# A change to a kernel

A Trainium2 kernel in raw Bass. Each change is traced through the code before it is run; then its result is given, and at the end why.

## The inputs

From the reference program:

~~~python
kernel_name = 'mk_gnn_resnorm_d4_gnn_r32_f1be43'
~~~

The reference program's inputs, by name, type and shape:

~~~text
x: float32 [3125, 128]
src: int32 [50000]
dst: int32 [50000]
edge_attr_128: float32 [50000, 128]
edge_weight: float32 [50000]
L0_gnn_globals_g: float32 [1, 128]
L0_gnn_W_e_k: float32 [128, 128]
L0_gnn_W_e_b: float32 [128]
L0_gnn_eps: float32 [1, 1]
L0_gnn_W1: float32 [256, 512]
L0_gnn_b1: float32 [512]
L0_gnn_W2: float32 [512, 128]
L0_gnn_b2: float32 [128]
L1_gnn_W_self0: float32 [128, 128]
L1_gnn_W_neigh0: float32 [128, 128]
L1_gnn_b0: float32 [128]
L1_gnn_W_self1: float32 [128, 128]
L1_gnn_W_neigh1: float32 [128, 128]
L1_gnn_b1: float32 [128]
L2_gnn_W: float32 [128, 128]
L2_gnn_gamma: float32 [128]
L2_gnn_beta: float32 [128]
L3_gnn_Wq: float32 [8, 128, 16]
L3_gnn_bq: float32 [8, 16]
L3_gnn_Wk: float32 [8, 128, 16]
L3_gnn_bk: float32 [8, 16]
L3_gnn_Wv: float32 [8, 128, 16]
L3_gnn_bv: float32 [8, 16]
L3_gnn_We: float32 [8, 16]
L3_gnn_Wskip: float32 [8, 128, 16]
L3_gnn_bskip: float32 [8, 16]
L3_gnn_Wo: float32 [128, 128]
L3_gnn_bo: float32 [128]
L3_gnn_gamma: float32 [128]
L3_gnn_beta: float32 [128]
~~~

## The kernel

This version passes the check below. Parts that the changes do not touch are left out, as marked.

~~~python
import concourse.bass as bass
from concourse import mybir
from contextlib import ExitStack
F32 = mybir.dt.float32
I32 = mybir.dt.int32
U32 = mybir.dt.uint32
BF16 = mybir.dt.bfloat16
ALU = mybir.AluOpType
ACT = mybir.ActivationFunctionType
AX = mybir.AxisListType
P = 128
D = 128
N, E = 3125, 50000
NT = -(-N // P)
NP = NT * P
TB = 7
NB = 56
ET = TB * NB
EP = ET * P
BW = TB * P
TK = 4
TP = ET // TK
H, HD = 8, 16
QW = D + H
MW = D + 2 * H
RW = MW + H
# ... lines 27 to 35 stand in the diff
    for step in range(head * slots):
        for lag, do in sections:
            if step >= lag:
                do(step - lag, (step - lag) % slots, (step - lag) // slots)
    with eng.Fori(head, count // slots) as i:
        for k in range(slots):
            for lag, do in sections:
                do(i * slots + (k - lag), (k - lag) % slots, i + (k - lag) // slots)
    for step in range(count, count + deepest):
        for lag, do in sections:
            if step - lag < count:
                do(step - lag, (step - lag) % slots, (step - lag) // slots)
class Products:
    def __init__(self, sem, stage, slots, names):
        self.slots = slots
        self.of = {name: sem(f"{stage}_{name}") for name in (names + " held").split()}
    def credit(self, eng):
        for s in self.of.values():
            eng.sem_inc(s, self.slots)
    def __getitem__(self, name):
        return self.of[name]
    def ready(self, eng, name, n):
        eng.wait_ge(self.of[name], n + (1 + self.slots))
    def hold(self, eng):
        eng.sem_inc(self.of["held"], 1)
    def free(self, eng, name, n, slots=None):
        eng.wait_ge(self.of[name], n + (1 + self.slots - (slots or self.slots)))
def gnn_kernel(nc, xp, srccol, dstcol, dstflat, dsthead, lasthead, headtail, wcol, edgesT, wmat, wrow, wbc, gvec, out):
    ctx = ExitStack()
    with ctx:
        def sb(name, shape, dt=F32):
            return ctx.enter_context(nc.sbuf_tensor(name, shape, dt))
        stage_sems = []
        gathered = [nc.alloc_semaphore(f"gathered{s}") for s in range(KS)]
        before = [0] * KS
        def wait_rows(eng, s, r, copies=1):
            eng.wait_ge(gathered[s], (r + 1) * (16 * copies) + before[s])
        def count_rows(slots, items, copies=1):
# ... lines 74 to 76 left out
        def sem(name):
            stage_sems.append(nc.alloc_semaphore(name))
            return stage_sems[-1]
# ... lines 80 to 93 left out
        q_table = dram("q_table", [NP, QW])
        q_starts = dram("q_starts", [EP + NP, QW])
        sums_att = dram("sums_att", [EP + P, RW])
# ... lines 97 to 107 stand in the diff
        tri = sb("tri", [P, P])
        iota_hi = sb("iota_hi", [P, NT])
        src_i = sb("src_i", [P, ET], I32)
        dst_i = sb("dst_i", [P, ET], I32)
# ... lines 112 to 123 left out
        c1 = sb("c1", [P, 4])
        rowmask = sb("rowmask", [P, NT])
        def flat_rows(table, n, width=BW):
            return table[bass.ds(n * width, width), :].rearrange("(t p) f -> p t f", p=P)
        def prepare():
            with ExitStack() as st:
                loaded, made, done, stored = sem("prep_loaded"), sem("prep_made"), sem("prep_done"), sem("prep_stored")
# ... lines 131 to 133 left out
                ht = st.enter_context(nc.sbuf_tensor("prep_ht", [TP, TK, 5], I32))
# ... lines 135 to 205 left out
                def ring(name, shape, dt=F32, slots=ES):
                    return [st.enter_context(nc.sbuf_tensor(f"e0_{name}{s}", shape, dt)) for s in range(slots)]
# ... lines 208 to 220 left out
                def as_tiles(ps):
                    return ps[:, 0:BW].rearrange("p (t f) -> p t f", f=P)
# ... lines 223 to 296 left out
                            nc.vector.tensor_copy(idx[s][:, :], src_i[:, bass.ds(n * TB, TB)].bitcast(U32)).then_inc(c["idx"], 1)
# ... lines 298 to 300 left out
                            mask_tile(dve, mask[s], drow[s], n).then_inc(c["mask"], 1)
# ... lines 302 to 330 left out
                def ring(name, shape, dt=F32, slots=ES):
                    return [st.enter_context(nc.sbuf_tensor(f"{stage}_{name}{s}", shape, dt)) for s in range(slots)]
# ... lines 333 to 343 left out
                def as_tiles(ps):
                    return ps[:, 0:BW].rearrange("p (t f) -> p t f", f=P)
# ... lines 346 to 413 left out
                            nc.vector.tensor_copy(idx[s][:, :], src_i[:, bass.ds(n * TB, TB)].bitcast(U32)).then_inc(c["idx"], 1)
# ... lines 415 to 417 left out
                            mask_tile(dve, mask[s], drow[s], n).then_inc(c["mask"], 1)
# ... lines 419 to 430 left out
        def degrees(stage, deg, with_rows):
            with ExitStack() as st:
                def tmp(name, dt=F32):
                    return st.enter_context(nc.sbuf_tensor(f"{stage}_{name}", [P, NT], dt))
# ... lines 435 to 483 left out
        def tile_of(buf, n):
            return buf[:, bass.ds(n, 1), :].rearrange("p j f -> p (j f)")
        def nodes_layer0():
# ... lines 487 to 493 stand in the diff
                hT, hid, res = ring("hT", [P, P]), ring("hid", [P, 4, P]), ring("res", [P, D])
                stat, mv, std = ring("stat", [P, 6]), ring("mv", [P, 2]), ring("std", [P, 2])
                ps = [st.enter_context(nc.psum_tensor(f"n0_ps{s}", [P, 512], F32)) for s in range(3)]
                with nc.Block() as block:
                    @block.sync
                    def _(sp):
                        c.credit(sp)
                        sp.dma_start(tail[:, :, :], tails(sums[0], D)).then_inc(tails_in, 16)
                        def store(n, s, r):
                            c.ready(sp, "norm", n)
# ... lines 504 to 517 left out
                    def _(pe):
                        pe.wait_ge(tails_in, 16)
                        def agg(n, s, r):
# ... lines 521 to 523 left out
                            nc.tensor.matmul(ps[0][:, 0:P], g[s][:, :], ident[:, :], start=True, stop=False)
                            for k in range(TK):
                                last = nc.tensor.matmul(ps[0][:, 0:P], tail[:, k, :], z[s][:, k, :], start=False, stop=(k == TK - 1))
                            last.then_inc(c["agg"], 1)
# ... lines 528 to 538 stand in the diff
                                last = nc.tensor.matmul(ps[2][:, 0:D], hid[s][:, k, :], wm[:, W_2 + k, :], start=False, stop=(k == 3))
                            last.then_inc(c["mm2"], 1)
                        pipelined(pe, NT, NS, [(0, agg), (1, up), (2, down)])
                    @block.scalar
                    def _(act):
                        def move(n, s, r):
                            c.ready(act, "agg", n)
                            c.free(act, "mm1", n)
                            nc.scalar.activation(hT[s][:, :], ps[0][:, 0:P], ACT.Copy).then_inc(c["ht"], 1)
                        def root(n, s, r):
# ... lines 549 to 555 stand in the diff
                            c.free(dve, "h", n)
                            nc.vector.tensor_copy(idx[s][:, :], col(end_row, n)).then_inc(c["idx"], 1)
                            c.free(dve, "agg", n)
                            pick(dve, z[s], n).then_inc(c["z"], 1)
                        def own(n, s, r):
                            wait_rows(dve, s, r)
                            dve.scalar_tensor_tensor(g[s][:, :], tile_of(x_now, n), one_eps[:, :], g[s][:, :], ALU.mult, ALU.add).then_inc(c["h"], 1)
# ... lines 563 to 569 stand in the diff
                            c.ready(dve, "mm2", n)
                            c.free(dve, "norm", n)
                            dve.tensor_tensor(res[s][:, :], ps[2][:, 0:D], tile_of(x_now, n), ALU.add).then_inc(c["res"], 1)
                            c.ready(dve, "res", n)
                            dve.bn_stats(stat[s][:, :], res[s][:, :]).then_inc(c["stat"], 1)
# ... lines 575 to 577 left out
                        def norm(n, s, r):
# ... lines 579 to 581 left out
                            dve.tensor_scalar(tile_of(x_now, n), res[s][:, :], mv[s][:, 0:1], std[s][:, 1:2], ALU.subtract, ALU.mult).then_inc(c["norm"], 1)
                        pipelined(dve, NT, NS, [(0, index), (1, own), (5, norm), (3, relu), (4, residual)])
            count_rows(NS, NT)
        def nodes_sage(stage, table, target, x_in, w_self, w_neigh, bias, final):
            with ExitStack() as st:
                def ring(name, shape, dt=F32, slots=NS):
                    return [st.enter_context(nc.sbuf_tensor(f"{stage}_{name}{s}", shape, dt)) for s in range(slots)]
                c = Products(sem, stage, NS, "idx z xs dg zt a tr at mm h sq root inv res stat var std rstd norm scaled scl_free")
                tails_in, stored = sem(f"{stage}_tails"), [sem(f"{stage}_stored{s}") for s in range(NS)]
                tail = ring("tail", [TP, TK, D], slots=1)[0]
                idx, g, z = ring("idx", [P, 1], U32), ring("g", [P, D]), ring("z", [TP, TK, P])
                xs, dg, aT = ring("xs", [P, D]), ring("dg", [P, P]), ring("aT", [P, 2, P])
                h, res, sq = ring("h", [P, D]), ring("res", [P, D]), ring("sq", [P, D])
                stat, mv, std, nrm = ring("stat", [P, 6]), ring("mv", [P, 2]), ring("std", [P, 2]), ring("nrm", [P, 3])
                scl = ring("scl", [P, D])
                ps = [st.enter_context(nc.psum_tensor(f"{stage}_ps{s}", [P, 512], F32)) for s in range(3)]
                with nc.Block() as block:
                    @block.sync
                    def _(sp):
                        c.credit(sp)
                        sp.dma_start(tail[:, :, :], tails(table, D)).then_inc(tails_in, 16)
                        def store(n, s, r):
# ... lines 604 to 606 left out
                        def retire(n, s, r):
# ... lines 608 to 634 left out
                            nc.tensor.matmul(ps[1][:, P:2 * P], xs[s][:, :], ident[:, :], start=True, stop=True).then_inc(c["tr"], 1)
# ... lines 636 to 640 left out
                            nc.tensor.matmul(ps[2][:, 0:D], aT[s][:, 1, :], wm[:, w_self, :], start=False, stop=True).then_inc(c["mm"], 1)
                        pipelined(pe, NT, NS, [(0, earlier), (1, turn), (2, product)])
                    @block.scalar
                    def _(act):
                        def own(n, s, r):
                            c.free(act, "tr", n)
                            nc.scalar.activation(xs[s][:, :], tile_of(x_in, n), ACT.Copy).then_inc(c["xs"], 1)
                        def move(n, s, r):
# ... lines 649 to 651 left out
                        def relu(n, s, r):
                            c.ready(act, "mm", n)
                            if final:
                                c.free(act, "res", n)
                            nc.scalar.activation(h[s][:, :] if final else tile_of(h_now, n), ps[2][:, 0:D], ACT.Relu).then_inc(c["h"], 1)
                        def square(n, s, r):
# ... lines 658 to 660 left out
                        def length(n, s, r):
                            c.ready(act, "sq", n)
                            c.free(act, "inv", n)
                            nc.scalar.activation(nrm[s][:, 1:2], nrm[s][:, 0:1], ACT.Sqrt).then_inc(c["root"], 1)
                        def root(n, s, r):
# ... lines 666 to 673 stand in the diff
                            c.free(dve, "a", n)
                            nc.vector.tensor_copy(idx[s][:, :], col(end_row, n)).then_inc(c["idx"], 1)
# ... lines 676 to 685 left out
                            dve.tensor_scalar(nrm[s][:, 2:3], nrm[s][:, 1:2], 1e-12, None, ALU.max).then_inc(c["stat"], 1)
# ... lines 687 to 690 left out
                            dve.scalar_tensor_tensor(res[s][:, :], h[s][:, :], nrm[s][:, 1:2], tile_of(x_now, n), ALU.mult, ALU.add).then_inc(c["res"], 1)
# ... lines 692 to 696 left out
                        def norm(n, s, r):
# ... lines 698 to 700 left out
                            dve.tensor_scalar(tile_of(x_now, n), res[s][:, :], mv[s][:, 0:1], std[s][:, 1:2], ALU.subtract, ALU.mult).then_inc(c["norm"], 1)
                            c.ready(dve, "norm", n)
                            c.free(dve, "scl_free", n)
                            dve.tensor_scalar(scl[s][:, :], tile_of(x_now, n), col(rs_out, n), None, ALU.mult).then_inc(c["scaled"], 1)
                        pipelined(dve, NT, NS, [(0, index), (1, whole)] + ([(5, norm), (4, residual)] if final else []))
            count_rows(NS, NT)
        def nodes_gcn():
            with ExitStack() as st:
                def ring(name, shape, dt=F32, slots=NS):
                    return [st.enter_context(nc.sbuf_tensor(f"n2_{name}{s}", shape, dt)) for s in range(slots)]
# ... lines 711 to 713 left out
                idx, g, z, aT = ring("idx", [P, 1], U32), ring("g", [P, D]), ring("z", [TP, TK, P]), ring("aT", [P, P])
# ... lines 715 to 741 left out
                            nc.tensor.matmul(ps[1][:, 0:P], g[s][:, :], ident[:, :], start=True, stop=True).then_inc(c["tr"], 1)
# ... lines 743 to 745 left out
                            nc.tensor.matmul(ps[2][:, 0:D], aT[s][:, :], wm[:, W_L2, :], start=True, stop=True).then_inc(c["mm"], 1)
# ... lines 747 to 758 left out
                            nc.vector.tensor_copy(idx[s][:, :], col(end_row, n)).then_inc(c["idx"], 1)
# ... lines 760 to 800 left out
        def batch_norm():
            with ExitStack() as st:
                k = Steps("bn")
                sq = st.enter_context(nc.sbuf_tensor("bn_sq", [P, NT, D], F32))
# ... lines 805 to 859 left out
        def project():
            with ExitStack() as st:
                def ring(name, shape, dt=F32, slots=NS):
                    return [st.enter_context(nc.sbuf_tensor(f"n3_{name}{s}", shape, dt)) for s in range(slots)]
                c = Products(sem, "n3", NS, "idx xs tr at mm q kv skip qe qw rows_free")
                stored = [sem(f"n3_stored{s}") for s in range(NS)]
                first_in, first_u, first_out = sem("n3_first_in"), sem("n3_first_u"), sem("n3_first_out")
                idx, xs, xT = ring("idx", [P, 1], U32), ring("xs", [P, D]), ring("xT", [P, P])
                q, kv, prod = ring("q", [P, QW]), ring("kv", [P, 2 * D]), ring("prod", [P, D])
# ... lines 869 to 875 stand in the diff
                        c.credit(sp)
                        with nc.allow_non_contiguous_dma(reason="five numbers per edge tile"):
                            sp.dma_start(firsts[:, :], headtail[:, :, 4]).then_inc(first_in, 16)
                        def store(n, s, r):
# ... lines 880 to 883 left out
                            c.hold(sp)
                            sp.dma_start(q_table[bass.ds(n * P, P), :], q[s][:, :]).then_inc(stored[s], 16)
                        def retire(n, s, r):
                            sp.wait_ge(stored[s], (r + 1) * 32)
# ... lines 888 to 894 stand in the diff
                        sp.wait_ge(first_out, 16)
                    @block.gpsimd
# ... lines 897 to 909 left out
                    @block.tensor
                    def _(pe):
# ... lines 912 to 923 stand in the diff
                        def own(n, s, r):
                            c.free(act, "tr", n)
                            nc.scalar.activation(xs[s][:, :], tile_of(x_now, n), ACT.Copy).then_inc(c["xs"], 1)
# ... lines 927 to 984 stand in the diff
                    return a.rearrange("p (t h) -> p t h", h=H)
                with nc.Block() as block:
                    @block.sync
                    def _(sp):
                        c.credit(sp)
                        def load(n, s, r):
                            c.free(sp, "mask", n, 2)
# ... lines 992 to 998 stand in the diff
                            c.hold(sp)
                            sp.dma_start(dh[s][:, :], dsthead[bass.ds(n * HR, HR), :]).then_inc(landed[s], 16)
                        pipelined(sp, NB, KS, [(0, load)])
                        for s in range(KS):
                            sp.wait_ge(stored[s], NB // KS * 16)
                    @block.gpsimd
                    def _(pool):
                        def gather(n, s, r):
# ... lines 1007 to 1009 left out
                            for t in range(TB):
                                pool.indirect_dma_start(kv[s][:, t, :], None, kv_table[:, :],
                                                        bass.IndirectOffsetOnAxis(ap=idx[s][:, t:t + 1], axis=0)).then_inc(gathered[s], 16)
                        pipelined(pool, NB, KS, [(0, gather)])
                    @block.tensor
                    def _(pe):
                        def fill(n, s, r):
# ... lines 1017 to 1029 stand in the diff
                            c.hold(pe)
                            nc.tensor.transpose(ps_a[0:HR, 0:P], al[s][:, :], ident[:, :]).then_inc(c["at"], 1)
                        def back(n, s, r):
                            c.ready(pe, "bs", n)
                            c.free(pe, "dif", n, 1)
                            c.free(pe, "m", n, 1)
                            c.hold(pe)
                            nc.tensor.transpose(ps_m[:, 0:HR], bs[s][:, :], ident[0:HR, 0:HR]).then_inc(c["mt"], 1)
                        def total(n, s, r):
                            c.ready(pe, "exv", n)
# ... lines 1040 to 1066 stand in the diff
                        pipelined(act, NB, KS, [(0, exp), (1, evac), (1, store)], head=2)
                    @block.vector
# ... lines 1069 to 1079 stand in the diff
                            dve.tensor_tensor(dif[s][:, :], al[s][:, :], ps_m[:, 0:HR], ALU.subtract).then_inc(c["dif"], 1)
                            row_free(dve, s, r)
                            dve.tensor_copy(row[s][:, :, MW:RW], heads(ps_m[:, 0:HR])).then_inc(c["m"], 1)
                        def maxima(n, s, r):
                            c.ready(dve, "at", n)
                            c.ready(dve, "brk2", n)
                            dve.tensor_tensor_scan(fs[s][:, :], brk[s][:, 0:P], ps_a[0:HR, 0:P], -BIG, ALU.add, ALU.max).then_inc(c["fs"], 1)
                            c.ready(dve, "fs", n)
                            c.free(dve, "mt", n, ES)
                            dve.tensor_tensor_scan(bs[s][:, ::-1], brk[s][:, P:0:-1], fs[s][:, ::-1], -BIG, ALU.add, ALU.max).then_inc(c["bs"], 1)
                        def index(n, s, r):
# ... lines 1091 to 1097 stand in the diff
                            c.ready(dve, "brk", n)
                            dve.tensor_scalar(brk[s][:, :], brk[s][:, :], -BIG, None, ALU.mult).then_inc(c["brk2"], 1)
                        def scores(n, s, r):
# ... lines 1101 to 1115 stand in the diff
                def tmp(name, shape, dt=F32):
                    return st.enter_context(nc.sbuf_tensor(f"j_{name}", shape, dt))
                loaded, dv, pe_s, ac, masked = sem("j_loaded"), sem("j_dve"), sem("j_pe"), sem("j_act"), sem("j_masked")
                tail, head = tmp("tail", [TP, TK, RW]), tmp("head", [TP, TK, H])
                ht, lastrow = tmp("ht", [TP, TK, 5], I32), tmp("lastrow", [H, ET + 2], I32)
                same, twice, both, lastf = (tmp(k, [TP, TK]) for k in "same twice both lastf".split())
                mm, dif, sc = tmp("mm", [TP, TK, H]), tmp("dif", [TP, 2, TK, H]), tmp("sc", [TP, 2, TK, H])
                brk, fs, bs = tmp("brk", [H, ET + 1]), tmp("fs", [H, ET]), tmp("bs", [H, ET])
# ... lines 1124 to 1182 left out
        def nodes_attention(scaled, att):
            with ExitStack() as st:
                def ring(name, shape, dt=F32, slots=NS):
                    return [st.enter_context(nc.sbuf_tensor(f"n4_{name}{s}", shape, dt)) for s in range(slots)]
# ... lines 1187 to 1193 stand in the diff
                        c.credit(sp)
                    @block.gpsimd
                    def _(pool):
                        def gather(n, s, r):
# ... lines 1198 to 1200 left out
                            pool.indirect_dma_start(g[s][:, :], None, sums_att[:, :],
                                                    bass.IndirectOffsetOnAxis(ap=idx[s][:, :], axis=0)).then_inc(gathered[s], 16)
                        pipelined(pool, NT, NS, [(0, gather)])
                    @block.tensor
# ... lines 1205 to 1213 stand in the diff
                    def _(dve):
                        def index(n, s, r):
                            c.free(dve, "sum", n)
                            nc.vector.tensor_copy(idx[s][:, :], col(end_row, n)).then_inc(c["idx"], 1)
                            c.free(dve, "zt", n)
# ... lines 1219 to 1227 stand in the diff
                                              en[s][:, :].unsqueeze(2).broadcast_to([P, H, HD]), ALU.mult).then_inc(c["t1"], 1)
                            dve.tensor_tensor(g[s][:, D:MW].rearrange("p (a h) -> p a h", h=H), g[s][:, D:MW].rearrange("p (a h) -> p a h", h=H),
# ... lines 1230 to 1236 stand in the diff
            with ExitStack() as st:
                scaled = st.enter_context(nc.sbuf_tensor("scaled", [TP, TK, SW], F32))
                att = st.enter_context(nc.sbuf_tensor("att", [P, NT, MW], F32))
                join_tails(scaled)
                nodes_attention(scaled, att)
                finish(att)
        def finish(att):
            with ExitStack() as st:
                k = Steps("fin")
                c = Products(sem, "fo", NS, "xs tr at mm res")
                sq = st.enter_context(nc.sbuf_tensor("fin_sq", [P, NT, D], F32))
                small = st.enter_context(nc.sbuf_tensor("fin_small", [P, 3, NT], F32))
                den = st.enter_context(nc.sbuf_tensor("fin_den", [P, NT, H], F32))
                xs = [st.enter_context(nc.sbuf_tensor(f"fin_xs{s}", [P, D], F32)) for s in range(NS)]
                xT = [st.enter_context(nc.sbuf_tensor(f"fin_xT{s}", [P, P], F32)) for s in range(NS)]
                ps = [st.enter_context(nc.psum_tensor(f"fin_ps{s}", [P, 512], F32)) for s in range(2)]
                dv, ac, stored = k.sem["dve"], k.sem["act"], k.sem["dma"]
                with nc.Block() as block:
# ... lines 1255 to 1267 left out
                            nc.tensor.matmul(ps[0][:, 0:P], xs[s][:, :], ident[:, :], start=True, stop=True).then_inc(c["tr"], 1)
# ... lines 1269 to 1272 left out
                            nc.tensor.matmul(ps[1][:, 0:D], xT[s][:, :], wm[:, W_O, :], start=False, stop=True).then_inc(c["mm"], 1)
                        pipelined(pe, NT, NS, [(0, turn), (1, product)])
                    @block.scalar
                    def _(act):
                        act.wait_ge(dv, 6)
                        def own(n, s, r):
                            c.free(act, "tr", n)
                            nc.scalar.activation(xs[s][:, :], tile_of(h_now, n), ACT.Copy).then_inc(c["xs"], 1)
# ... lines 1281 to 1304 left out
                            dve.tensor_tensor(tile_of(h_now, n), ps[1][:, 0:D], tile_of(x_now, n), ALU.add).then_inc(c["res"], 1)
# ... lines 1306 to 1335 left out
def kernel(**inputs):
# ... lines 1337 to 1357 left out
    first, last = dst[0::P], dst[P - 1::P]
    after = [np.append(v[1:], np.int32(-1)) for v in (first, last)]
# ... lines 1360 to 1362 left out
    dsthead = np.repeat(window.reshape(ET, 1, P + 2), H, 1).reshape(ET * H, P + 2)
    lastrow = np.full((ET + 2,), -1, np.int32)
    lastrow[1:ET + 1] = last
    mats = cut(a["L0_gnn_W_e_k"]) + cut(a["L0_gnn_W1"]) + cut(a["L0_gnn_W2"])
# ... lines 1367 to 1374 stand in the diff
    given = {
        "xp": x, "srccol": per_partition(src), "dstcol": per_partition(dst), "dstflat": flat, "dsthead": dsthead,
        "lasthead": np.broadcast_to(lastrow, (H, ET + 2)), "headtail": headtail, "wcol": per_partition(wts),
# ... lines 1378 to 1388 left out
~~~

## The check

Each version is built for the chip and then run in the instruction-level simulator with its race detector on. The run must end, and the outputs must be finite and agree with the reference within bounds. A version can fail by a data race, a semaphore race, a deadlock, NaN or inf, wrong values, a read of memory that it has not written, or a refusal by the build. The simulator fills memory that was never written with NaN and refuses most reads of bytes that still belong to an earlier tile. The race detector takes semaphore waits and drains, with what follows from them, as order. Queue order serves between TensorE's matmuls and transposes, except in the row-tile case below; on another engine it does not order a compute instruction's write after an earlier compute instruction's read, whatever the distance. It also counts as data races, when nothing orders them, two engines on one PSUM bank and 32-partition quadrant, reads included; two matmuls from different row tiles of one tiling mode into one bank and quadrant; and two Pool instructions in which different Q7 cores both read or both write the same 16 partitions, the cores being counted from each operand's start partition. A wait on an engine's compute instruction covers its earlier compute instructions. Most reads of SBUF or PSUM bytes last written under another tensor's name are refused, padding included.

## Change 1, to the kernel above

~~~diff
--- before.py
+++ after.py
@@ -27,9 +27,13 @@
 SW = MW + H + 1
 ES = 4
 KS = 8
+RS = 2
+BANK = 512
+PT = BANK // MW
+TM = TB // PT * PT
 NS = 5
 BIG = 1.0e30
-assert NB % KS == 0 and KS % ES == 0 and NT % NS == 0 and EP >= E and ET == TK * TP
+assert TM == TB - 1 and NB % KS == 0 and KS % ES == 0 and NT % NS == 0 and EP >= E and ET == TK * TP
 def pipelined(eng, count, slots, sections, head=1):
     deepest = max(lag for lag, _ in sections)
     assert deepest <= slots and count % slots == 0
@@ -97,11 +101,11 @@
         x_now = sb("x_now", [P, NT, D])
         h_now = sb("h_now", [P, NT, D])
         wm = sb("wm", [P, 23, D])
-        wr = sb("wr", [1, 8, D])
-        bc = sb("bc", [P, 7, D])
+        wr = sb("wr", [1, 4, D])
+        bc = sb("bc", [P, 11, D])
         W_E, W_1, W_1G, W_2, W_S0, W_N0, W_S1, W_N1, W_L2, W_Q, W_O = 0, 1, 5, 9, 13, 14, 15, 16, 17, 18, 22
-        R_B2, R_S0, R_S1, R_Q, R_O = 0, 1, 2, 3, 7
-        B_EB, B_G2, B_B2, B_WE, B_G3, B_B3, B_B1 = range(7)
+        R_B2, R_S0, R_S1, R_O = range(4)
+        B_EB, B_G2, B_B2, B_WE, B_G3, B_B3, B_B1, B_Q = range(8)
         ident = sb("ident", [P, P])
         ones = sb("ones", [P, P])
         iota = sb("iota", [P, P])
@@ -487,7 +491,7 @@
             with ExitStack() as st:
                 def ring(name, shape, dt=F32, slots=NS):
                     return [st.enter_context(nc.sbuf_tensor(f"n0_{name}{s}", shape, dt)) for s in range(slots)]
-                c = Products(sem, "n0", NS, "idx z h agg ht mm1 hid mm2 res stat var std rstd norm")
+                c = Products(sem, "n0", NS, "idx z h agg ht mm1 hid hid2 mm2 res stat var std rstd norm")
                 tails_in, stored = sem("n0_tails"), sem("n0_stored")
                 tail = ring("tail", [TP, TK, D], slots=1)[0]
                 idx, g, z = ring("idx", [P, 1], U32), ring("g", [P, D]), ring("z", [TP, TK, P])
@@ -528,11 +532,13 @@
                         def up(n, s, r):
                             c.ready(pe, "ht", n)
                             c.free(pe, "hid", n, 1)
+                            c.free(pe, "hid2", n, 1)
                             for k in range(4):
                                 last = nc.tensor.matmul(ps[1][:, k * P:(k + 1) * P], wm[:, W_1 + k, :], hT[s][:, :], start=True, stop=True)
                             last.then_inc(c["mm1"], 1)
                         def down(n, s, r):
                             c.ready(pe, "hid", n)
+                            c.ready(pe, "hid2", n)
                             c.free(pe, "res", n, 1)
                             nc.tensor.matmul(ps[2][:, 0:D], ones[0:1, :], wr[:, R_B2, :], start=True, stop=False)
                             for k in range(4):
@@ -549,7 +555,13 @@
                             c.ready(act, "var", n)
                             c.free(act, "rstd", n)
                             nc.scalar.activation(std[s][:, 0:1], mv[s][:, 1:2], ACT.Sqrt, bias=eps5[:, :]).then_inc(c["std"], 1)
-                        pipelined(act, NT, NS, [(0, move), (3, root)])
+                        def relu(n, s, r):
+                            c.ready(act, "mm1", n)
+                            c.free(act, "mm2", n)
+                            for k in range(2, 4):
+                                last = nc.scalar.activation(hid[s][:, k, :], ps[1][:, k * P:(k + 1) * P], ACT.Relu, bias=c1[:, k:k + 1])
+                            last.then_inc(c["hid2"], 1)
+                        pipelined(act, NT, NS, [(4, root), (0, move), (1, relu)])
                     @block.vector
                     def _(dve):
                         def index(n, s, r):
@@ -563,7 +575,7 @@
                         def relu(n, s, r):
                             c.ready(dve, "mm1", n)
                             c.free(dve, "mm2", n)
-                            for k in range(4):
+                            for k in range(2):
                                 last = dve.tensor_scalar(hid[s][:, k, :], ps[1][:, k * P:(k + 1) * P], c1[:, k:k + 1], 0.0, ALU.add, ALU.max)
                             last.then_inc(c["hid"], 1)
                         def residual(n, s, r):
@@ -666,8 +678,8 @@
                             c.ready(act, "var", n)
                             c.free(act, "rstd", n)
                             nc.scalar.activation(std[s][:, 0:1], mv[s][:, 1:2], ACT.Sqrt, bias=eps5[:, :]).then_inc(c["std"], 1)
-                        tail_end = [(2, square), (3, length), (4, root)] if final else []
-                        pipelined(act, NT, NS, [(0, own), (0, move), (1, relu)] + tail_end)
+                        tail_end = [(4, root), (3, length), (2, square)] if final else []
+                        pipelined(act, NT, NS, tail_end + [(0, own), (0, move), (1, relu)])
                     @block.vector
                     def _(dve):
                         def index(n, s, r):
@@ -869,7 +881,10 @@
                 firsts = ring("first", [TP, TK], I32, 1)[0]
                 firstu = ring("firstu", [TP, TK], U32, 1)[0]
                 qfirst = ring("qfirst", [TP, TK, QW], F32, 1)[0]
-                ps = [st.enter_context(nc.psum_tensor(f"n3_ps{s}", [P, 512], F32)) for s in range(2)]
+                bq = ring("bq", [P, D], F32, 1)[0]
+                biased = sem("n3_biased")
+                ps_t = st.enter_context(nc.psum_tensor("n3_pst", [P, 512], F32))
+                ps = [st.enter_context(nc.psum_tensor(f"n3_ps{s}", [P, 512], F32)) for s in range(NS)]
                 with nc.Block() as block:
                     @block.sync
                     def _(sp):
@@ -888,7 +903,7 @@
                             c.hold(sp)
                             wait_rows(sp, s, r)
                             sp.sem_inc(c["rows_free"], 1)
-                        pipelined(sp, NT, NS, [(0, store), (1, retire)])
+                        pipelined(sp, NT, NS, [(0, store), (3, retire)])
                         sp.wait_ge(picked, 16 * TK)
                         sp.dma_start(q_starts[0:EP, :].rearrange("(k p e) f -> p k e f", e=P, p=TP)[:, :, 0, :],
                                      qfirst[:, :, :]).then_inc(first_out, 16)
@@ -912,12 +927,12 @@
                         def turn(n, s, r):
                             c.ready(pe, "xs", n)
                             c.free(pe, "at", n, 1)
-                            nc.tensor.matmul(ps[0][:, 0:P], xs[s][:, :], ident[:, :], start=True, stop=True).then_inc(c["tr"], 1)
+                            c.hold(pe)
+                            nc.tensor.transpose(ps_t[:, 0:P], xs[s][:, :], ident[:, :]).then_inc(c["tr"], 1)
                         def product(n, s, r):
                             c.ready(pe, "at", n)
-                            c.free(pe, "skip", n, 1)
-                            nc.tensor.matmul(ps[1][:, :], ones[0:1, :], wr[:, R_Q:R_Q + 4, :].rearrange("p a f -> p (a f)"), start=True, stop=False)
-                            nc.tensor.matmul(ps[1][:, :], xT[s][:, :], wm[:, W_Q:W_Q + 4, :].rearrange("p a f -> p (a f)"), start=False, stop=True).then_inc(c["mm"], 1)
+                            c.free(pe, "skip", n)
+                            nc.tensor.matmul(ps[s][:, :], xT[s][:, :], wm[:, W_Q:W_Q + 4, :].rearrange("p a f -> p (a f)"), start=True, stop=True).then_inc(c["mm"], 1)
                         pipelined(pe, NT, NS, [(0, turn), (1, product)])
                     @block.scalar
                     def _(act):
@@ -927,58 +942,65 @@
                         def move(n, s, r):
                             c.ready(act, "tr", n)
                             c.free(act, "mm", n)
-                            nc.scalar.activation(xT[s][:, :], ps[0][:, 0:P], ACT.Copy).then_inc(c["at"], 1)
-                        def split(n, s, r):
-                            c.ready(act, "mm", n)
-                            c.free(act, "rows_free", n)
-                            c.free(act, "qw", n)
-                            nc.scalar.activation(q[s][:, 0:D], ps[1][:, 0:D], ACT.Copy, scale=0.25).then_inc(c["q"], 1)
-                            nc.scalar.activation(kv[s][:, :], ps[1][:, D:3 * D], ACT.Copy).then_inc(c["kv"], 1)
-                            nc.scalar.activation(tile_of(h_now, n), ps[1][:, 3 * D:4 * D], ACT.Copy).then_inc(c["skip"], 1)
-                        pipelined(act, NT, NS, [(0, own), (0, move), (1, split)])
+                            nc.scalar.activation(xT[s][:, :], ps_t[:, 0:P], ACT.Copy).then_inc(c["at"], 1)
+                        pipelined(act, NT, NS, [(0, own), (0, move)])
                     @block.vector
                     def _(dve):
                         dve.wait_ge(first_in, 16)
                         dve.tensor_scalar(firstu[:, :], firsts[:, :], float(NP - 1), None, ALU.min).then_inc(first_u, 1)
+                        dve.tensor_scalar(bq[:, :], bc[:, B_Q, :], 0.25, None, ALU.mult).then_inc(biased, 1)
+                        dve.wait_ge(biased, 1)
+                        def split(n, s, r):
+                            c.ready(dve, "mm", n)
+                            c.free(dve, "rows_free", n)
+                            dve.scalar_tensor_tensor(q[s][:, 0:D], ps[s][:, 0:D], 0.25, bq[:, :], ALU.mult, ALU.add).then_inc(c["q"], 1)
+                            dve.tensor_tensor(kv[s][:, :], ps[s][:, D:3 * D], bc[:, B_Q + 1:B_Q + 3, :].rearrange("p a f -> p (a f)"), ALU.add).then_inc(c["kv"], 1)
+                            dve.tensor_tensor(tile_of(h_now, n), ps[s][:, 3 * D:4 * D], bc[:, B_Q + 3, :], ALU.add).then_inc(c["skip"], 1)
                         def with_edges(n, s, r):
                             c.ready(dve, "q", n)
-                            c.free(dve, "qw", n)
                             dve.tensor_tensor(prod[s][:, :], q[s][:, 0:D], bc[:, B_WE, :], ALU.mult).then_inc(c["qe"], 1)
                             c.ready(dve, "qe", n)
                             dve.tensor_reduce(q[s][:, D:QW], prod[s][:, :].rearrange("p (h d) -> p h d", d=HD), AX.X, ALU.add).then_inc(c["qw"], 1)
                         def index(n, s, r):
                             c.free(dve, "rows_free", n)
                             nc.vector.tensor_copy(idx[s][:, :], col(start_row, n)).then_inc(c["idx"], 1)
-                        pipelined(dve, NT, NS, [(0, index), (1, with_edges)])
+                        pipelined(dve, NT, NS, [(0, index), (2, split), (2, with_edges)])
             count_rows(NS, NT)
         def edges_attention():
             with ExitStack() as st:
                 def ring(name, shape, dt=F32, slots=ES):
                     bufs = [st.enter_context(nc.sbuf_tensor(f"e4_{name}{s}", shape, dt)) for s in range(slots)]
                     return bufs * (KS // slots)
-                c = Products(sem, "e4", KS, "mask idx brk brk2 fq fw prod red wq al at fs bs mt dif m ex exw exv p s evp evs")
+                c = Products(sem, "e4", KS, "mask idx brk brk2 fq prod red wq al at fs bs mt dif m ex exw exv p evp")
                 landed = [sem(f"e4_landed{s}") for s in range(KS)]
                 stored = [sem(f"e4_stored{s}") for s in range(KS)]
                 HR = TB * H
-                drow, qs, kv = ring("drow", [P, TB, P], I32, 2), ring("qs", [P, TB, QW]), ring("kv", [P, TB, 2 * D], slots=KS)
+                drow, qs, kv = ring("drow", [P, TB, P], I32, 2), ring("qs", [P, TB, QW], slots=RS), ring("kv", [P, TB, 2 * D], slots=KS)
                 dh, brk = ring("dh", [HR, P + 2], I32), ring("brk", [HR, P + 1])
-                mask, row, idx = ring("mask", [P, TB, P]), ring("row", [P, TB, RW]), ring("idx", [P, TB], U32)
+                mask, row, idx = ring("mask", [P, TB, P], slots=KS), ring("row", [P, TB, RW], slots=RS), ring("idx", [P, TB], U32, KS)
                 prod = ring("prod", [P, TB, D], slots=1)[0]
                 red, wq, al = ring("red", [P, HR]), ring("wq", [P, HR]), ring("al", [P, HR])
                 fs, bs, dif = ring("fs", [HR, P]), ring("bs", [HR, P]), ring("dif", [P, HR])
-                es, exv = ring("es", [P, TB, 2 * H]), ring("exv", [P, TB, D], slots=2)
-                ps_q = st.enter_context(nc.psum_tensor("e4_q", [P, 1024], F32))
-                ps_p = st.enter_context(nc.psum_tensor("e4_p", [P, 1024], F32))
-                ps_w, ps_s, ps_a, ps_m = (st.enter_context(nc.psum_tensor(f"e4_{k}", [P, 512], F32)) for k in "wsam")
-                def as_tiles(ps):
-                    return ps[:, 0:BW].rearrange("p (t f) -> p t f", f=P)
+                msg = ring("msg", [P, TB, MW], slots=RS)
+                ps_q, ps_p = (st.enter_context(nc.psum_tensor(f"e4_{k}", [P, 3 * BANK], F32)) for k in "qp")
+                ps_a, ps_m = (st.enter_context(nc.psum_tensor(f"e4_{k}", [P, BANK], F32)) for k in "am")
+                def in_bank(ps, t, width):
+                    at = t // PT * BANK + t % PT * width
+                    return ps[:, at:at + width]
+                def many(ps, width, lo, hi):
+                    return ps[:, 0:TM // PT * BANK].rearrange("p (b c) -> p b c", c=BANK)[:, :, 0:PT * width] \
+                        .rearrange("p b (t f) -> p b t f", f=width)[:, :, :, lo:hi]
+                def one(ps, width, lo, hi):
+                    return in_bank(ps, TM, width)[:, lo:hi]
+                def by_bank(a):
+                    return a[:, 0:TM, :].rearrange("p (b t) f -> p b t f", t=PT)
                 def row_free(eng, s, r):
-                    if s >= ES:
+                    if s >= RS:
                         c.hold(eng)
-                        eng.wait_ge(stored[s - ES], (r + 1) * 16)
+                        eng.wait_ge(stored[s - RS], (r + 1) * 16)
                     elif not (isinstance(r, int) and r == 0):
                         c.hold(eng)
-                        eng.wait_ge(stored[s + KS - ES], r * 16)
+                        eng.wait_ge(stored[s + KS - RS], r * 16)
                 def weights(n):
                     return w_col[:, bass.ds(n * TB, TB)].unsqueeze(2).broadcast_to([P, TB, H])
                 def heads(a):
@@ -992,7 +1014,7 @@
                             c.hold(sp)
                             sp.dma_start(drow[s][:, :, :].rearrange("p t e -> p (t e)"),
                                          dstflat[bass.ds(n * BW + 1, BW)].partition_broadcast(P)).then_inc(landed[s], 16)
-                            c.free(sp, "fw", n, ES)
+                            c.free(sp, "fq", n, RS)
                             c.hold(sp)
                             sp.dma_start(qs[s][:, :, :], flat_rows(q_starts, n)).then_inc(landed[s], 16)
                             c.free(sp, "brk", n, ES)
@@ -1017,13 +1039,10 @@
                             c.ready(pe, "mask", n)
                             pe.wait_ge(landed[s], (r + 1) * 48)
                             c.free(pe, "prod", n, 1)
-                            for t in range(TB):
-                                last = nc.tensor.matmul(as_tiles(ps_q)[:, t, :], mask[s][:, t, :], qs[s][:, t, 0:D], start=True, stop=True)
-                            last.then_inc(c["fq"], 1)
                             c.free(pe, "wq", n, 1)
                             for t in range(TB):
-                                last = nc.tensor.matmul(ps_w[:, t * H:(t + 1) * H], mask[s][:, t, :], qs[s][:, t, D:QW], start=True, stop=True)
-                            last.then_inc(c["fw"], 1)
+                                last = nc.tensor.matmul(in_bank(ps_q, t, QW), mask[s][:, t, :], qs[s][:, t, :], start=True, stop=True)
+                            last.then_inc(c["fq"], 1)
                         def turn(n, s, r):
                             c.ready(pe, "al", n)
                             c.free(pe, "fs", n, 1)
@@ -1040,27 +1059,22 @@
                             c.ready(pe, "exw", n)
                             c.free(pe, "evp", n, 1)
                             for t in range(TB):
-                                last = nc.tensor.matmul(as_tiles(ps_p)[:, t, :], mask[s][:, t, :], exv[s][:, t, :], start=True, stop=True)
+                                last = nc.tensor.matmul(in_bank(ps_p, t, MW), mask[s][:, t, :], msg[s][:, t, :], start=True, stop=True)
                             last.then_inc(c["p"], 1)
-                            c.free(pe, "evs", n, 1)
-                            for t in range(TB):
-                                last = nc.tensor.matmul(ps_s[:, t * 2 * H:(t + 1) * 2 * H], mask[s][:, t, :], es[s][:, t, :], start=True, stop=True)
-                            last.then_inc(c["s"], 1)
                         pipelined(pe, NB, KS, [(4, total), (2, back), (0, fill), (1, turn)])
                     @block.scalar
                     def _(act):
                         def exp(n, s, r):
                             c.ready(act, "dif", n)
-                            c.free(act, "s", n, ES)
-                            nc.scalar.activation(es[s][:, :, 0:H], heads(dif[s][:, :]), ACT.Exp).then_inc(c["ex"], 1)
+                            c.free(act, "p", n, RS)
+                            nc.scalar.activation(msg[s][:, :, D:D + H], heads(dif[s][:, :]), ACT.Exp).then_inc(c["ex"], 1)
                         def evac(n, s, r):
                             row_free(act, s, r)
                             c.ready(act, "p", n)
-                            nc.scalar.activation(row[s][:, :, 0:D], as_tiles(ps_p), ACT.Copy).then_inc(c["evp"], 1)
-                            c.ready(act, "s", n)
-                            nc.scalar.activation(row[s][:, :, D:MW], ps_s[:, 0:TB * 2 * H].rearrange("p (t f) -> p t f", f=2 * H), ACT.Copy).then_inc(c["evs"], 1)
+                            nc.scalar.activation(by_bank(row[s])[:, :, :, 0:MW], many(ps_p, MW, 0, MW), ACT.Copy)
+                            nc.scalar.activation(row[s][:, TM, 0:MW], one(ps_p, MW, 0, MW), ACT.Copy).then_inc(c["evp"], 1)
                         def store(n, s, r):
-                            c.ready(act, "evs", n)
+                            c.ready(act, "evp", n)
                             c.hold(act)
                             c.ready(act, "m", n)
                             act.dma_start(flat_rows(sums_att, n), row[s][:, :, :]).then_inc(stored[s], 16)
@@ -1069,11 +1083,11 @@
                     def _(dve):
                         def message(n, s, r):
                             c.ready(dve, "ex", n)
-                            dve.tensor_tensor(es[s][:, :, H:2 * H], es[s][:, :, 0:H], weights(n), ALU.mult).then_inc(c["exw"], 1)
-                            c.free(dve, "p", n, 2)
-                            dve.tensor_tensor(exv[s][:, :, :].rearrange("p t (h d) -> p t h d", d=HD),
+                            dve.tensor_tensor(msg[s][:, :, D + H:MW], msg[s][:, :, D:D + H], weights(n), ALU.mult).then_inc(c["exw"], 1)
+                            c.free(dve, "p", n, RS)
+                            dve.tensor_tensor(msg[s][:, :, 0:D].rearrange("p t (h d) -> p t h d", d=HD),
                                               kv[s][:, :, D:2 * D].rearrange("p t (h d) -> p t h d", d=HD),
-                                              es[s][:, :, 0:H].unsqueeze(3).broadcast_to([P, TB, H, HD]), ALU.mult).then_inc(c["exv"], 1)
+                                              msg[s][:, :, D:D + H].unsqueeze(3).broadcast_to([P, TB, H, HD]), ALU.mult).then_inc(c["exv"], 1)
                         def differ(n, s, r):
                             c.ready(dve, "mt", n)
                             c.free(dve, "ex", n, ES)
@@ -1091,7 +1105,7 @@
                             nc.vector.tensor_copy(idx[s][:, :], src_i[:, bass.ds(n * TB, TB)].bitcast(U32)).then_inc(c["idx"], 1)
                         def masks(n, s, r):
                             dve.wait_ge(landed[s], (r + 1) * 48)
-                            c.free(dve, "s", n, ES)
+                            c.free(dve, "p", n)
                             mask_tile(dve, mask[s], drow[s], n).then_inc(c["mask"], 1)
                             c.free(dve, "bs", n, ES)
                             dve.tensor_tensor(brk[s][:, :], dh[s][:, 0:P + 1], dh[s][:, 1:P + 2], ALU.not_equal).then_inc(c["brk"], 1)
@@ -1101,15 +1115,16 @@
                             c.ready(dve, "fq", n)
                             wait_rows(dve, s, r, TB)
                             c.free(dve, "red", n, 1)
-                            dve.tensor_tensor(prod[:, :, :], as_tiles(ps_q), kv[s][:, :, 0:D], ALU.mult).then_inc(c["prod"], 1)
-                            c.ready(dve, "fw", n)
-                            dve.tensor_tensor(heads(wq[s][:, :]), heads(ps_w[:, 0:HR]), weights(n), ALU.mult).then_inc(c["wq"], 1)
+                            dve.tensor_tensor(by_bank(prod), many(ps_q, QW, 0, D), by_bank(kv[s])[:, :, :, 0:D], ALU.mult)
+                            dve.tensor_tensor(prod[:, TM, :], one(ps_q, QW, 0, D), kv[s][:, TM, 0:D], ALU.mult).then_inc(c["prod"], 1)
+                            dve.tensor_tensor(by_bank(heads(wq[s][:, :])), many(ps_q, QW, D, QW), by_bank(weights(n)), ALU.mult)
+                            dve.tensor_tensor(heads(wq[s][:, :])[:, TM, :], one(ps_q, QW, D, QW), weights(n)[:, TM, :], ALU.mult).then_inc(c["wq"], 1)
                             c.ready(dve, "prod", n)
                             dve.tensor_reduce(red[s][:, :], prod[:, :, :].rearrange("p t (h d) -> p (t h) d", d=HD), AX.X, ALU.add).then_inc(c["red"], 1)
                             c.ready(dve, "red", n)
                             c.free(dve, "dif", n, ES)
                             dve.tensor_tensor(al[s][:, :], red[s][:, :], wq[s][:, :], ALU.add).then_inc(c["al"], 1)
-                        pipelined(dve, NB, KS, [(4, message), (3, differ), (2, maxima), (0, index), (0, masks), (1, scores)], head=2)
+                        pipelined(dve, NB, KS, [(7, message), (6, differ), (5, maxima), (0, index), (3, masks), (4, scores)], head=2)
             count_rows(KS, NB, TB)
         def join_tails(scaled):
             with ExitStack() as st:
@@ -1187,7 +1202,7 @@
                 c = Products(sem, "n4", NS, "idx z zt nl en t1 t2 sum")
                 idx, g, z = ring("idx", [P, 1], U32), ring("g", [P, RW]), ring("z", [TP, TK, P])
                 nl, en = ring("nl", [P, 1]), ring("en", [P, H])
-                ps = st.enter_context(nc.psum_tensor("n4_ps", [P, 512], F32))
+                ps = [st.enter_context(nc.psum_tensor(f"n4_ps{s}", [P, 512], F32)) for s in range(NS)]
                 with nc.Block() as block:
                     @block.sync
                     def _(sp):
@@ -1205,9 +1220,9 @@
                     def _(pe):
                         def earlier(n, s, r):
                             c.ready(pe, "z", n)
-                            c.free(pe, "sum", n, 1)
+                            c.free(pe, "sum", n)
                             for k in range(TK):
-                                last = nc.tensor.matmul(ps[:, 0:SW], z[s][:, k, :], scaled[:, k, :], start=(k == 0), stop=(k == TK - 1))
+                                last = nc.tensor.matmul(ps[s][:, 0:SW], z[s][:, k, :], scaled[:, k, :], start=(k == 0), stop=(k == TK - 1))
                             last.then_inc(c["zt"], 1)
                         pipelined(pe, NT, NS, [(0, earlier)])
                     @block.vector
@@ -1219,9 +1234,9 @@
                             pick(dve, z[s], n).then_inc(c["z"], 1)
                         def whole(n, s, r):
                             c.ready(dve, "zt", n)
-                            dve.tensor_scalar(nl[s][:, :], ps[:, RW:SW], -1.0, 1.0, ALU.mult, ALU.add).then_inc(c["nl"], 1)
+                            dve.tensor_scalar(nl[s][:, :], ps[s][:, RW:SW], -1.0, 1.0, ALU.mult, ALU.add).then_inc(c["nl"], 1)
                             c.ready(dve, "nl", n)
-                            dve.tensor_scalar(en[s][:, :], ps[:, MW:RW], nl[s][:, 0:1], None, ALU.add).then_inc(c["en"], 1)
+                            dve.tensor_scalar(en[s][:, :], ps[s][:, MW:RW], nl[s][:, 0:1], None, ALU.add).then_inc(c["en"], 1)
                             c.ready(dve, "en", n)
                             wait_rows(dve, s, r)
                             dve.tensor_tensor(g[s][:, 0:D].rearrange("p (h d) -> p h d", d=HD), g[s][:, 0:D].rearrange("p (h d) -> p h d", d=HD),
@@ -1230,7 +1245,7 @@
                                               en[s][:, :].unsqueeze(1).broadcast_to([P, 2, H]), ALU.mult).then_inc(c["t2"], 1)
                             c.ready(dve, "t1", n)
                             c.ready(dve, "t2", n)
-                            dve.tensor_tensor(tile_of(att, n), g[s][:, 0:MW], ps[:, 0:MW], ALU.add).then_inc(c["sum"], 1)
+                            dve.tensor_tensor(tile_of(att, n), g[s][:, 0:MW], ps[s][:, 0:MW], ALU.add).then_inc(c["sum"], 1)
                         pipelined(dve, NT, NS, [(0, index), (1, whole)])
             count_rows(NS, NT)
         def layer3_nodes():
@@ -1367,8 +1382,9 @@
     for k in ("L1_gnn_W_self0", "L1_gnn_W_neigh0", "L1_gnn_W_self1", "L1_gnn_W_neigh1", "L2_gnn_W"):
         mats += cut(a[k])
     mats += [heads_last(a[f"L3_gnn_W{k}"]) for k in ("q", "k", "v", "skip")] + [a["L3_gnn_Wo"]]
-    rows = [a["L0_gnn_b2"], a["L1_gnn_b0"], a["L1_gnn_b1"]] + [a[f"L3_gnn_b{k}"].reshape(-1) for k in ("q", "k", "v", "skip", "o")]
+    rows = [a["L0_gnn_b2"], a["L1_gnn_b0"], a["L1_gnn_b1"]] + [a["L3_gnn_bo"]]
     wide = [a["L0_gnn_W_e_b"], a["L2_gnn_gamma"], a["L2_gnn_beta"], a["L3_gnn_We"].reshape(-1), a["L3_gnn_gamma"], a["L3_gnn_beta"], a["L3_gnn_beta"]]
+    wide += [a[f"L3_gnn_b{k}"].reshape(-1) for k in ("q", "k", "v", "skip")]
     gvec = np.concatenate([a["L0_gnn_globals_g"].reshape(P, 1), np.broadcast_to(a["L0_gnn_eps"], (P, 1)), a["L0_gnn_b1"].reshape(4, P).T], 1)
     def per_partition(v):
         return v.reshape(ET, P).T
~~~

### Trace

1. The diff, in order.
 - Constants: RS=2, BANK=512, PT=512//144=3, TM=6. `wr` goes from 8 to 4 rows and `bc` from 7 to 11, with the q/k/v/skip biases moved to `bc`.
 - Layer 0: new product `hid2`. ACT `relu` takes k=2,3 and DVE keeps k=0,1, all from `ps[1]`. ACT sections become `[(4, root), (0, move), (1, relu)]`.
 - Sage: ACT sections reordered.
 - Project: one `ps` per slot plus `ps_t`. `split` moves to DVE at lag 2, `turn` becomes a transpose, and `retire` goes to lag 3.
 - Edge attention: `msg` replaces `es`/`exv`. `ps_q` and `ps_p` take three banks each, `qs`/`row` rings have 2 slots, `mask`/`idx` 8, and DVE lags change.
 - `nodes_attention`: five PSUM banks. Host: `rows` and `wide` follow the new layout.

2. Constants and host. `rows` holds b2, two sage biases and bo, which matches `R_B2, R_S0, R_S1, R_O = range(4)`. `wide` has 7+4=11 entries and B_Q=7, so B_Q..B_Q+3 are 7..10. The assert holds, since TM=6=TB-1. This closes.

3. Semaphore arithmetic. `credit` adds `slots`. `ready` waits for n+1+slots, so product n is made. `free(name, n)` waits for n+1, so product n-slots is made. `free(..., 1)` means product n-1.

4. Layer 0, writes to `ps[1]`. `up(n)` waits for both `hid` and `hid2` of n-1, and `down(n)` waits for both of n. PE is therefore ordered against both readers, and `hid[s]` is fully written before mm2.

5. Layer 0, the two readers. `ps[1]` is [P, 512] F32, 2 KiB per partition, exactly one bank. ACT reads columns 256:512 and DVE reads 0:256, both on all four quadrants. The Trainium skill's PSUM page says that ScalarE and VectorE reads of one bank and quadrant collide even at disjoint columns. Does anything order ACT relu(n) and DVE relu(n)? Each waits for `mm1` of n and for `free("mm2", n)`; neither waits for the other's product directly.

6. An indirect order may exist. At DVE step n+3 the list runs norm(n-2), then relu(n). Norm's chain comes from `std`, made by ACT root(n-2) at ACT step n+2, after ACT relu(n) at step n+1. If the omitted lines before norm wait on `std`, that wait covers ACT relu(n) for n≥2.

7. The first trips do not have it. DVE relu(0) is at step 3 and relu(1) at step 4, while norm first runs at step 5. DVE step 3 runs index(3), own(2), relu(0). `free("agg", 3)` needs 4 and the credit already gives 5. own(2) waits only for its gathered rows, which come from the index and the gather. None of these follows ACT relu(0). In the other direction, ACT step 1 runs move(1), relu(0): waits on agg(1) and mm1(0), which come from own(1) and PE and precede DVE relu(0). So for n=0 and n=1 two engines read one bank and quadrant with no order. ACT relu(0) and DVE relu(0) become eligible at the same `mm1` increment. The suspicion stands.

8. Sage. `tail_end` only runs later stages first within one step: root(step-4), length(step-3), square(step-2). None uses what `own`, `move` or `relu` make in the same step, so no printed wait is turned round.

9. Project, data. PSUM is 1+5=6 banks. `split` waits for mm(n) and rows_free(n-5). Rows_free(n-5) follows the stores of n-5, which need qw, so dropping `free("qw")` still protects `prod` and `q`. `bq` is awaited through `biased`.

10. Project, progress. `index(n)` waits for rows_free >= n+1; at n=5 that is 6, five credits plus retire(0). SP runs `[(0, store), (3, retire)]`, so at step 3 store(3) precedes retire(0). store(3) writes out `q[3]`, whose last product comes from split(3)/with_edges(3) at DVE step 5, and there index(5) comes first. Its wait lines are left out, but the rows it stores exist only after that step. Hence index(5) waits for retire(0), behind store(3), behind DVE step 5. With retire at lag 1 it stood behind store(1), made at DVE step 2. This is a cycle in layer 3, reached after layer 0.

11. Edge attention, shapes. `in_bank` gives t=6 bank 2 column 0; t=5 with width 144 ends at 512+288+144=944, inside bank 1. Three + three + one + one banks make 8. `many` covers banks 0 and 1 as a four-dimensional pattern, the rank the message product uses already.

12. Edge attention, order. `msg` is rewritten after p(n-2). `qs` is reloaded after fq(n-2). `row_free` at n=2 waits for stored[0]>=16, and at n=8 for stored[6]>=16, both of row n-2. `idx` with 8 slots: scores(n-8) waited for that gather several steps before index(n). PE step k needs message(k-4), maxima(k-2), mask(k) and scores(k-1), all at DVE step k+3 in that order, so no cycle shows. The deepest lag 7 is within 8.

13. `nodes_attention`: five banks, with `free("sum", n)` per slot. PE writes and DVE reads of a slot are chained by `zt` and `sum`.

14. Weighing. Two faults stand: the unordered ACT and DVE reads of layer 0's `ps[1]` at n=0 and 1, and the cycle between `index`, `store` and `retire` in layer 3. Neither depends on timing, and the bank conflict lies in the first node layer, long before the hang can be met. The forecast is a PSUM bank conflict reported first, with the hang behind it.

Verdict before the run: it fails with a data race (chance of passing: 4 in 100).

### Result

The version failed with a data race.

~~~text
PsumBankConflict: PSUM bank conflict (core 0): DVE READ(n0_ps1) and the earlier Activation READ(n0_ps1) both use PSUM bank 1, partitions 0-31, and nothing orders them: the earlier instruction is Activation instruction #284 and engine DVE is only synchronized with Activation instructions through #282.
Prior Instruction I-1848 : ACT Activation wait:S[n0_mm2]>=1 out=[dt.float32@n0_hid0_set+256:[[512, 128], [1, 128]]] in=[dt.float32@n0_ps1_set+256:[[512, 128], [1, 128]], dt.float32@c1_set+2:[[4, 128], [1, 1]], 1, 0] func=ActivationFunctionType.Relu 
Current Instruction I-2001 : DVE TensorScalarPtr wait:S[n0_mm2]>=1 out=[dt.float32@n0_hid0_set:[[512, 128], [1, 128]]] in=[dt.float32@n0_ps1_set:[[512, 128], [1, 128]], dt.float32@c1_set:[[4, 128], [1, 1]], 0] op0=AluOpType.add reverse0=False op1=AluOpType.max reverse1=False apply_transpose=False is_tensor_scalar_addr=False is_scalar_tensor_tensor=False is_tensor_tensor_scan=False negate_second_output=False 
~~~

## Trying a fix

Steps 5 to 7: Activation #284 is the first `relu` reading `n0_ps1`, while DVE is synchronized only through #282. A fourth bank for `k` 2 and 3 keeps the engines parallel, unlike a wait. Step 10's layer 3 cycle needs `retire` one step earlier.

~~~diff
--- before.py
+++ after.py
@@ -498,5 +498,5 @@
                 hT, hid, res = ring("hT", [P, P]), ring("hid", [P, 4, P]), ring("res", [P, D])
                 stat, mv, std = ring("stat", [P, 6]), ring("mv", [P, 2]), ring("std", [P, 2])
-                ps = [st.enter_context(nc.psum_tensor(f"n0_ps{s}", [P, 512], F32)) for s in range(3)]
+                ps = [st.enter_context(nc.psum_tensor(f"n0_ps{s}", [P, 512], F32)) for s in range(4)]
                 with nc.Block() as block:
                     @block.sync
@@ -535,5 +535,5 @@
                             c.free(pe, "hid2", n, 1)
                             for k in range(4):
-                                last = nc.tensor.matmul(ps[1][:, k * P:(k + 1) * P], wm[:, W_1 + k, :], hT[s][:, :], start=True, stop=True)
+                                last = nc.tensor.matmul(ps[1 + k // 2 * 2][:, k * P:(k + 1) * P], wm[:, W_1 + k, :], hT[s][:, :], start=True, stop=True)
                             last.then_inc(c["mm1"], 1)
                         def down(n, s, r):
@@ -560,5 +560,5 @@
                             c.free(act, "mm2", n)
                             for k in range(2, 4):
-                                last = nc.scalar.activation(hid[s][:, k, :], ps[1][:, k * P:(k + 1) * P], ACT.Relu, bias=c1[:, k:k + 1])
+                                last = nc.scalar.activation(hid[s][:, k, :], ps[3][:, k * P:(k + 1) * P], ACT.Relu, bias=c1[:, k:k + 1])
                             last.then_inc(c["hid2"], 1)
                         pipelined(act, NT, NS, [(4, root), (0, move), (1, relu)])
@@ -904,5 +904,5 @@
                             wait_rows(sp, s, r)
                             sp.sem_inc(c["rows_free"], 1)
-                        pipelined(sp, NT, NS, [(0, store), (3, retire)])
+                        pipelined(sp, NT, NS, [(0, store), (2, retire)])
                         sp.wait_ge(picked, 16 * TK)
                         sp.dma_start(q_starts[0:EP, :].rearrange("(k p e) f -> p k e f", e=P, p=TP)[:, :, 0, :],
~~~

DVE now reads only `ps[1]` and Activation only `ps[3]`; `up` still waits for both readers. The stage takes four of eight banks. In project, `index(5)` waits for `retire(0)`, now behind `store(2)`, whose rows come from DVE step 4, so the cycle is gone. What remains is the left-out waits of `store` and the Pool section, and the rebuilt edge attention, which the first failure hid from the run. Chance of passing: 80 in 100.

The patched version passed the check.

The run confirms that the patched version passes; it tested neither the bank split nor `(2, retire)` alone and was not on a chip. The bank split cures the race, adds no wait and takes one more PSUM bank. "DVE now reads only `ps[1]` and Activation only `ps[3]`" is false: DVE also reads `ps[2]` and ACT `ps[0]`. `(2, retire)` rests on the left-out waits of `store`; that the cycle would have hung was not run.

## Why change 1 failed

The deciding rule is the PSUM bank rule, in the message and in the Trainium skill's PSUM page: two engines on one bank and 32-partition quadrant collide, reads included, at disjoint columns too. Before the change DVE alone read `ps[1]`, with `for k in range(4)`, and PE rewrote it only after `hid`.

A chip would be harmed whenever the two reads overlap: that page reports `PSUM_COLLISION` and mostly wrong data for ScalarE-read with VectorE-read.

The trace in hindsight. The forecast of the bank conflict was right. Step 5 set the question and step 7 decided it; the message bears out n=0. That n=1 is also unordered is not shown by the run, but follows: no DVE wait up to relu(1) in step 4 is on anything that follows ACT relu(1); `mm1` of 2, which does follow it through `hid2` of 1, is first awaited by DVE in step 5.

Step 6 rests on left-out lines before norm, and says so.

The second fault, step 10, never showed in a run. Its cycle follows from the printed section lists, given that `store` waits for the rows of `split` and `with_edges`, which is left out. The patched version lacks it: `(2, retire)` puts retire(0) behind store(2), made at DVE step 4. Listing `retire` before `store` at lag 3 would give the same order of stores and retires in the steady state.

To carry over. When two engines share one PSUM bank and 32-partition quadrant, check that their accesses are ordered at the first pipeline trips too, even where both only read and their columns are disjoint, or give each engine its own bank.
